# A change to a kernel

A Trainium2 kernel in Tile for eight cores. Each change is traced through the code before it is run; then its result is given, and at the end why.

## The inputs

From the reference program:

~~~python
kernel_name = 'mk_adaln_d1_jaxref_r4_1663d6'
~~~

The reference program's inputs, by name, type and shape, before any split over the cores:

~~~text
L0_attn_hidden_states: bfloat16 [2, 2048, 512]
L0_attn_in_proj_w: bfloat16 [2048, 512]
L0_attn_conv_w: bfloat16 [1024, 1, 4]
L0_attn_conv_b: bfloat16 [1024]
L0_attn_x_proj_w: bfloat16 [160, 1024]
L0_attn_dt_proj_w: bfloat16 [1024, 128]
L0_attn_dt_proj_b: bfloat16 [1024]
L0_attn_A_log: bfloat16 [1024, 16]
L0_attn_D: bfloat16 [1024]
L0_attn_out_proj_w: bfloat16 [512, 1024]
L0_ffn_factors: bfloat16 [8, 512, 512]
L0_ffn_bias: bfloat16 [512]
L0_c: bfloat16 [2, 512]
L0_wmod: bfloat16 [512, 3072]
~~~

## The kernel

This version passes the check below. Parts that the changes do not touch are left out, as marked.

~~~python
from contextlib import ExitStack
import numpy as np
import concourse.bass as bass
from concourse import mybir
BF = mybir.dt.bfloat16
F32 = mybir.dt.float32
AF = mybir.ActivationFunctionType
ALU = mybir.AluOpType
GROUPS = [list(range(8))]
W8 = ("core_a", "core_b", "hbm")
P = 128
NST = 16
EPS = 1e-5
NCH = 4
TC = 512
H = 256
NG = NCH * NST
WARM = 5
def input_shard_spec():
    return {
        "L0_attn_hidden_states": ("core_a", None, None),
        "L0_attn_x_proj_w": (None, W8),
        "L0_attn_dt_proj_w": (W8, None),
        "L0_attn_dt_proj_b": (W8,),
        "L0_attn_A_log": (W8, None),
        "L0_attn_D": (W8,),
        "L0_attn_out_proj_w": (None, W8),
        "L0_ffn_factors": (None, W8, None),
        "L0_wmod": (None, W8),
    }
def kernel(tc, ins, outs):
    nc = tc.nc
    x = ins["L0_attn_hidden_states"]
# ... lines 34 to 39 left out
    with ExitStack() as es:
        const = es.enter_context(tc.sbuf_pool(name="const", bufs=1))
        work = es.enter_context(tc.sbuf_pool(name="work", bufs=2))
        small = es.enter_context(tc.sbuf_pool(name="small", bufs=4))
        bcp = es.enter_context(tc.sbuf_pool(name="bcp", bufs=2))
        scp = es.enter_context(tc.sbuf_pool(name="scp", bufs=3))
        psm = es.enter_context(tc.psum_pool(name="psm", bufs=3))
        psb = es.enter_context(tc.psum_pool(name="psb", bufs=2))
        psy = es.enter_context(tc.psum_pool(name="psy", bufs=1))
# ... lines 49 to 51 left out
        def exchange(dst, src, **word):
            while open_colls:
                yield
            open_colls.append(1)
# ... lines 56 to 63 left out
        def gather(dst, src, pat="R p f -> S p R f"):
            return exchange(dst, src, repeat=pat)
        def a2a(dst, src, pat="R p S f -> S p R f"):
# ... lines 67 to 73 left out
        nc.scalar.activation(warm[:], zero1[:], AF.Silu)
        ones = const.tile([P, P], F32, name="ones")
        nc.gpsimd.memset(ones[:], 1.0)
        ident = const.tile([P, P], BF, name="ident")
        nc.gpsimd.affine_select(out=ident[:], in_=ones[:], pattern=[[1, P]], base=0, channel_multiplier=-1,
                                compare_op=ALU.is_equal, fill=0.0)
        cmod = const.tile([8, P], BF, name="cmod")
        nc.scalar.dma_start(out=cmod[:], in_=ins["L0_c"][:, :].rearrange("b (k p) -> (b k) p", p=P))
        wmod = bcp.tile([P, 4, 384], BF, name="wmod", tag="Ct")
        nc.sync.dma_start(out=wmod[:], in_=ins["L0_wmod"][:, :].rearrange("(k p) n -> p k n", p=P))
        convb = const.tile([8, P], BF, name="convb")
        nc.scalar.dma_start(out=convb[:], in_=ins["L0_attn_conv_b"][:].rearrange("(k p) -> k p", p=P))
        convw = const.tile([P, 8, 4], BF, name="convw")
        nc.scalar.dma_start(out=convw[:], in_=ins["L0_attn_conv_w"][:, :, :].rearrange("(k p) o t -> p k (o t)", p=P))
        winh = [bcp.tile([P, 4, 512], BF, name=f"winh{i}", tag="Bt") for i in range(2)]
        w_in = ins["L0_attn_in_proj_w"]
# ... lines 90 to 95 left out
        win = bcp.tile([P, 512], BF, name="win", tag="Ct")
        xr = [const.tile([P, 512], BF, name=f"xr{c}") for c in range(NCH)]
        def load_x(c):
            nc.sync.dma_start(out=xr[c][:], in_=x[0, bass.ds(q * P + c * TC, P), :])
        xh = const.tile([P, 512], BF, name="xh")
        nc.vector.memset(xh[:], 0.0)
        x4 = x[0].rearrange("(c t) h -> c t h", c=NCH)
# ... lines 103 to 107 left out
        nc.sync.dma_start(out=tab[:], in_=table_dram[bass.ds(pid, 1), :].rearrange("a b -> (a b)").partition_broadcast(P))
        for i in range(1, 4):
            load_wh(i)
        wxp0 = const.tile([P, P], BF, name="wxp0")
        nc.sync.dma_start(out=wxp0[:], in_=ins["L0_attn_x_proj_w"][0:P, :])
        wxp1 = const.tile([32, P], BF, name="wxp1")
        nc.sync.dma_start(out=wxp1[:], in_=ins["L0_attn_x_proj_w"][P:160, :])
        nc.sync.dma_start(out=win[:], in_=w_in[bass.ds(pid * P + 1024, P), :])
# ... lines 116 to 123 stand in the diff
        nc.sync.dma_start(out=dvec[:], in_=ins["L0_attn_D"][:].rearrange("(p o) -> p o", o=1))
        load_x(2)
        load_x(3)
        wout = const.tile([P, 4, P], BF, name="wout")
        nc.sync.dma_start(out=wout[:], in_=ins["L0_attn_out_proj_w"][:, :].rearrange("(k p) e -> p k e", p=P))
        biasr = const.tile([1, 512], BF, name="biasr")
        nc.sync.dma_start(out=biasr[:], in_=ins["L0_ffn_bias"][:].rearrange("(o e) -> o e", o=1))
        epst = const.tile([P, 1], F32, name="epst")
        nc.gpsimd.memset(epst[:], EPS)
        nhalf = const.tile([P, 1], F32, name="nhalf")
        nc.gpsimd.memset(nhalf[:], -0.5)
        onesb = const.tile([16, P], BF, name="onesb")
        S = [const.tile([P, 4, 2, H + 2], BF, name=f"S{g}") for g in range(2)]
        for g in range(2):
            nc.gpsimd.memset(S[g][:, :, :, 0:1], 0.0)
# ... lines 139 to 144 stand in the diff
            mvt = small.tile([P, 2], F32, name="mvt")
            nc.vector.bn_aggr(mvt[:rows], st[:rows])
            rs = small.tile([P, 1], F32, name="rs")
            if on_pool:
                ve = small.tile([P, 1], F32, name="ve")
                nc.gpsimd.tensor_tensor(out=ve[:rows], in0=mvt[:rows, 1:2], in1=epst[:rows], op=ALU.add)
                nc.gpsimd.tensor_tensor(out=rs[:rows], in0=ve[:rows], in1=nhalf[:rows], op=ALU.pow)
            else:
                lv = small.tile([P, 1], F32, name="ve")
                nc.scalar.activation(lv[:rows], mvt[:rows, 1:2], AF.Ln, bias=epst[:rows])
                nc.scalar.activation(rs[:rows], lv[:rows], AF.Exp, scale=-0.5)
            return mvt, rs
# ... lines 157 to 163 stand in the diff
        gmod = gather(modall[:], mods[:])
        next(gmod)
        def transpose_w(src, pool_, tag):
            tp = pool_.tile([P, 512], BF, name="tpw", tag=tag)
            for k in range(4):
                nc.tensor.transpose(tp[:, k * P:(k + 1) * P], src[:, k * P:(k + 1) * P], ident[:])
            return tp
        def make_wt(e):
            tp = transpose_w(winh[e // 4][:, e % 4, :], psy, "yp")
            if e % 2:
                nc.scalar.activation(WT[0][:, e, :], tp[:], AF.Copy)
            else:
                nc.vector.tensor_copy(WT[0][:, e, :], tp[:])
        ctp = psm.tile([P, 8], BF, name="ctp", tag="mm")
        nc.tensor.transpose(ctp[:], cmod[:], ident[0:8, 0:8])
        csil = const.tile([P, 8], BF, name="csil")
        nc.scalar.activation(csil[:], ctp[:], AF.Silu)
        cbp = psm.tile([P, 8], BF, name="cbp", tag="mm")
        nc.tensor.transpose(cbp[:], convb[:], ident[0:8, 0:8])
        cbt = const.tile([P, 8], F32, name="cbt")
        nc.vector.tensor_copy(cbt[:], cbp[:])
        modp = psm.tile([P, 3, 2], F32, name="modp", tag="mm")
# ... lines 186 to 193 left out
        xn0 = work.tile([P, 512], BF, name="xn0", bufs=1, tag="xn1")
        mv0 = const.tile([P, 2, 2], F32, name="mv0")
        for i, src in enumerate((xh, xr[0])):
# ... lines 197 to 202 left out
        nc.gpsimd.tensor_tensor(out=ve0[:], in0=mv0[:, :, 1], in1=epst[:].to_broadcast([P, 2]), op=ALU.add)
        rs0 = const.tile([P, 2], F32, name="rs0")
        nc.gpsimd.tensor_tensor(out=rs0[:], in0=ve0[:], in1=nhalf[:].to_broadcast([P, 2]), op=ALU.pow)
# ... lines 206 to 208 left out
        cdiag = work.tile([P, 32, P], BF, name="cdiag", tag="OR", bufs=1)
        def conv_diag(i):
            if i % 4 < 2:
                nc.vector.tensor_scalar(out=cdiag[:, i, :], in0=ident[:], scalar1=convwf[:, i:i + 1], scalar2=None, op0=ALU.mult)
            elif i % 4 == 2:
                nc.scalar.activation(cdiag[:, i, :], ident[:], AF.Copy, scale=convwf[:, i:i + 1])
            else:
                nc.gpsimd.tensor_tensor(out=cdiag[:, i, :], in0=ident[:], in1=convwf[:, i:i + 1].to_broadcast([P, P]), op=ALU.mult)
# ... lines 217 to 221 left out
        tx = psm.tile([P, 4, P], BF, name="tx", tag="mm")
        for k in range(4):
            nc.tensor.transpose(tx[:, k, :], xn0[:, k * P:(k + 1) * P], ident[:])
        th = psm.tile([P, 4, 12], BF, name="th", tag="po", bufs=1)
        for k in range(4):
            nc.tensor.transpose(th[:, k, :], xh[0:12, k * P:(k + 1) * P], ident[0:12, 0:12])
        XPT = const.tile([P, 8, 160], BF, name="XPT")
        xp_my = const.tile([P, 160], BF, name="xp_my")
        mv3 = modall[:].rearrange("p r (j b) -> p (r j) b", b=2)
        mtmp = const.tile([P, 24], F32, name="mtmp")
        nc.vector.tensor_scalar(out=mtmp[:], in0=mv3[:, :, 0], scalar1=tab[:, 0:1], scalar2=None, op0=ALU.mult)
        m = const.tile([P, 24], F32, name="m")
        nc.vector.scalar_tensor_tensor(out=m[:], in0=mv3[:, :, 1], scalar=tab[:, 1:2], in1=mtmp[:], op0=ALU.mult, op1=ALU.add)
        ca1 = const.tile([P, 4], F32, name="ca1")
        nc.vector.tensor_scalar(out=ca1[:], in0=m[:, 4:8], scalar1=1.0, scalar2=None, op0=ALU.add)
        sa, sb = m[:, 0:4], m[:, 12:16]
# ... lines 238 to 244 stand in the diff
                nc.scalar.activation(dst, src, AF.Identity, scale=ca1[:, k:k + 1], bias=sa[:, k:k + 1])
            else:
                nc.vector.tensor_scalar(out=dst, in0=src, scalar1=ca1[:, k:k + 1], scalar2=sa[:, k:k + 1], op0=ALU.mult, op1=ALU.add)
        h0 = hTs[(0,)]
        for k in range(4):
            modulate(k % 2, h0[:, k, 0, 3:w], tx[:, k, :], k)
            modulate(not k % 2, h0[:, k, :, 0:3], thv[:, k, 0:1, :], k)
        nc.vector.tensor_scalar(out=h0[:, :, 0, 0:3], in0=h0[:, :, 0, 0:3], scalar1=tab[:, 2:3], scalar2=None, op0=ALU.mult)
        pwarm = psy.tile([P, TC], F32, name="pwarm", tag="yp")
        for _ in range(WARM):
            nc.tensor.matmul(pwarm[:], lhsT=ident[:], rhs=xr[0][:], start=True, stop=True)
        UA, GA, DL, BC = [None] * NCH, [None] * NCH, [None] * NCH, [None] * NCH
        def deint(ap):
            return ap.rearrange("p t (j two) -> p t two j", two=2)
        def par_out(ap):
            return ap.rearrange("p t (two j) -> p t two j", two=2)
        def inproj(chs, e, ):
            nt = len(chs)
            pp = psm.tile([P, nt, w], F32, name="ph", tag="mm")
            for k in range(4):
                nc.tensor.matmul(pp[:], lhsT=WT[0][:, e, k * P:(k + 1) * P], rhs=hTs[chs][:, k, :, :], start=(k == 0), stop=(k == 3))
            return pp
        def evac_h(chs, e, pp, dve):
            hp = work.tile([P, len(chs), w], BF, name=f"hp{len(chs)}", bufs=3)
            if dve:
                nc.vector.tensor_copy(hp[:], pp[:])
            else:
                nc.scalar.activation(hp[:], pp[:], AF.Copy)
            return hp
        def conv(chs, e, hp, pool_, tag):
            pc = pool_.tile([P, len(chs), P], F32, name="pc", tag=tag)
            for t in range(4):
                nc.tensor.matmul(pc[:], lhsT=cdiag[:, e * 4 + t, :], rhs=hp[:, :, t:t + P], start=(t == 0), stop=(t == 3))
# ... lines 278 to 292 stand in the diff
            return t[:].rearrange("p r t f -> p r (t f)")
        def xproj(chs, u):
            nt = len(chs)
            dl = work.tile([P, nt * P], BF, name="dl", bufs=1)
            bc = work.tile([32, nt * P], BF, name="bc", bufs=1)
            pd = psm.tile([P, nt, P], F32, name="pd", tag="mm")
            for e in range(8):
                nc.tensor.matmul(pd[:], lhsT=XPT[:, e, 0:P], rhs=u[:, e], start=(e == 0), stop=(e == 7))
            pb = psm.tile([32, nt, P], F32, name="pb", tag="mm")
# ... lines 302 to 304 left out
            nc.scalar.activation(dl[:], pd[:].rearrange("p t f -> p (t f)"), AF.Copy)
            nc.scalar.activation(bc[:], pb[:].rearrange("p t f -> p (t f)"), AF.Copy)
            yield dl, bc
        def send_dl_bc(chs, dl, bc):
            nt = len(chs)
            DLt = recv_tile(nt, f"DL{chs[0]}")
            yield from gather(fl(DLt), dl[:])
            BCd = nc.dram_tensor(f"BC{chs[0]}", [32, nt * 2, 8, 64], BF)
            yield from gather(BCd[:, :, :, :], bc[:].rearrange("p (t j) -> p t j", j=64), "R p t j -> S p t R j")
            for t, c in enumerate(chs):
                DL[c] = DLt[:, :, t, :]
                BC[c] = BCd[:, 2 * t:2 * t + 2, :, :].rearrange("n t r j -> n t (r j)")
        def send_u(chs, u):
            Ut = recv_tile(len(chs), f"U{chs[0]}")
            yield from a2a(fl(Ut), fl(u))
            for t, c in enumerate(chs):
                UA[c] = Ut[:, :, t, :]
        def send_g(chs, gt):
            Gt = recv_tile(len(chs), f"G{chs[0]}")
            yield from a2a(fl(Gt), fl(gt))
            for t, c in enumerate(chs):
                GA[c] = Gt[:, :, t, :]
        def front_now(chs, u, raw, side):
# ... lines 328 to 330 left out
            for e in range(9):
                if e < 8:
                    hp = evac_h(chs, e, pps.pop(e), raw or e % 2 == 0)
# ... lines 334 to 340 left out
        c0, c1 = (0,), (1,)
        sts, xns = {}, {}
        gG = gather(WT[1][:], wt_my[:])
        gX = gather(XPT[:], xp_my[:])
        def ln_late(c, e):
            if e == 0:
                sts[c] = ln_stats(xr[c][:], P, True)
            else:
                xns[c] = work.tile([P, 512], BF, name=f"xn{c}", tag=f"xn{c % 2}", bufs=1)
                normalize(xr[c][:], P, xns[c][:], sts[c])
        def side0(e):
# ... lines 352 to 356 left out
            if e == 3:
                side0.tpx = psy.tile([P, 160], BF, name="tpx", tag="yp")
                nc.tensor.transpose(side0.tpx[:, 0:P], wxp0[:], ident[:])
                nc.tensor.transpose(side0.tpx[:, P:160], wxp1[:], ident[0:32, 0:32])
            if e == 5:
# ... lines 362 to 364 left out
                side0.tp = transpose_w(win, psy, "yp")
            if e == 7:
                nc.vector.tensor_copy(wt_my[:], side0.tp[:])
                run(gG)
        u0 = send_tile(1, "u0")
        next(gX)
        front_now(c0, u0, False, side0)
        ln_late(1, 0)
        ln_late(1, 1)
        xg = xproj(c0, u0)
        next(xg)
        dl, bc = next(xg)
        run(send_dl_bc(c0, dl, bc))
        run(send_u(c0, u0))
        tx1 = psm.tile([P, 4, P], BF, name="tx", tag="mm")
        for k in range(4):
            nc.tensor.transpose(tx1[:, k, :], xns[1][:, k * P:(k + 1) * P], ident[:])
        modulate(0, hTs[c1][:, 0, :, 0:3], thv[:, 0, 1:2, :], 0)
        for k in range(4):
            if k:
                modulate(0, hTs[c1][:, k, :, 0:3], thv[:, k, 1:2, :], k)
            modulate(1, hTs[c1][:, k, 0, 3:w], tx1[:, k, :], k)
        nc.vector.tensor_scalar(out=m[:, 16:20], in0=m[:, 16:20], scalar1=1.0, scalar2=None, op0=ALU.add)
        cb1 = m[:, 16:20]
        gvs = {}
        for nm, i0 in (("ga", 8), ("gb", 20)):
            g_ = m[:, i0:i0 + 4]
            sg = const.tile([P, 4], F32, name=nm + "s")
            nc.vector.tensor_scalar(out=sg[:], in0=g_, scalar1=0.0, scalar2=2.0, op0=ALU.is_ge, op1=ALU.mult)
            ab = const.tile([P, 4], F32, name=nm + "a")
            nc.vector.scalar_tensor_tensor(out=ab[:], in0=g_, scalar=-1.0, in1=g_, op0=ALU.mult, op1=ALU.max)
            nc.vector.tensor_scalar(out=ab[:], in0=ab[:], scalar1=0.25, scalar2=None, op0=ALU.max)
            gv = const.tile([P, 4], F32, name=nm + "v")
            nc.vector.scalar_tensor_tensor(out=gv[:], in0=sg[:], scalar=-1.0, in1=ab[:], op0=ALU.add, op1=ALU.mult)
            gvs[nm] = gv
        aneg = const.tile([P, NST], F32, name="aneg")
        tp = psm.tile([P, P], BF, name="tpd", tag="mm")
# ... lines 402 to 409 stand in the diff
        nc.vector.tensor_scalar(out=ddiag[:], in0=ident[:], scalar1=dvf[:], scalar2=None, op0=ALU.mult)
        def pview(ap):
            return ap.rearrange("p r (t j) -> p t r j", t=2)
# ... lines 413 to 430 stand in the diff
                yield
                nc.scalar.activation(e1[:], e1[:], AF.Ln, bias=1.0)
# ... lines 433 to 446 stand in the diff
            yield
        def side1(e):
            if e in (0, 1):
                ln_late(e + 2, 0)
            if e in (2, 3):
                ln_late(e, 1)
            if e >= 5:
                next(pg0)
        u1 = send_tile(1, "u1")
        pg0 = prep(0)
        front_now(c1, u1, True, side1)
        nc.scalar.preload_act_table_set("natural_log_exp_and_others")
        nc.scalar.activation(aneg[:], alog[:], AF.Exp)
        nc.vector.tensor_scalar(out=aneg[:], in0=aneg[:], scalar1=-1.0, scalar2=None, op0=ALU.mult)
        run(pg0)
# ... lines 462 to 468 stand in the diff
            nc.sync.dma_start(out=bs[:], in_=BC[c][0:16, 0, :])
            cs = small.tile([16, TC], BF, name="cs", bufs=1)
            nc.sync.dma_start(out=cs[:], in_=BC[c][16:32, 0, :])
            yield
            yield
            bcm = small.tile([16, TC], BF, name="bcm", bufs=1)
            nc.gpsimd.tensor_tensor(out=bcm[:], in0=bs[:], in1=cs[:], op=ALU.mult)
            pq = psm.tile([P, TC], F32, name="pq", tag="mm")
            yield
            nc.tensor.matmul(pq[:], lhsT=onesb[:], rhs=bcm[:], start=True, stop=True)
            q0 = work.tile([P, TC], BF, name="q0")
            nc.scalar.activation(q0[:], pq[:], AF.Copy)
            yield
            nc.gpsimd.tensor_tensor(out=q0[:], in0=q0[:], in1=d["dtu"][:, 0, :], op=ALU.mult)
            d["q0"] = q0
            yield
        def silu_run(*tiles):
            for t_ in tiles:
# ... lines 487 to 492 stand in the diff
            prev = None
            for k in range(5):
                cur = None
                if k < 4:
                    cur = psm.tile([P, nt, P], BF, name="tph", tag="mm")
                    for t, c in enumerate(chs):
                        nc.tensor.transpose(cur[:, t, :], xns[c][:, k * P:(k + 1) * P], ident[:])
                if k > 0:
                    modulate(1, hT[:, k - 1, :, 3:w], prev[:], k - 1)
                prev = cur
                yield
            u = send_tile(nt, f"u{chs[0]}")
            pps, hps, pcs = {}, {}, {}
            for e in range(10):
                if 1 <= e <= 8:
                    hps[e - 1] = evac_h(chs, e - 1, pps.pop(e - 1), False)
                if e >= 3:
                    evac_u(u, e - 3, pcs.pop(e - 3), False)
                if e < 8:
                    pps[e] = inproj(chs, e)
                if e >= 2:
                    pcs[e - 2] = conv(chs, e - 2, hps.pop(e - 2), psm, "mm")
# ... lines 515 to 522 stand in the diff
            yield
            yield
            dl, bc = next(xg)
            yield
            yield from send_dl_bc(chs, dl, bc)
            yield from send_u(chs, u)
        def send1():
            dl, bc = next(xg1)
# ... lines 531 to 563 stand in the diff
            WO, WF = WOF[:, 0:8], WOF[:, 8:12]
            yield from gather(WO, wo_my[:])
# ... lines 566 to 577 stand in the diff
            for row in gate_row("ga"):
                yield
            for e in range(8):
                nc.gpsimd.tensor_tensor(out=WO[:, e, :], in0=WO[:, e, :], in1=row[:], op=ALU.mult)
                yield
            fac = work.tile([64, 8, 512], BF, name="fac", tag="OR", bufs=1)
            nc.sync.dma_start(out=fac[:], in_=ins["L0_ffn_factors"][:, :, :].rearrange("r p e -> p r e"))
            for row in gate_row("gb"):
                yield
# ... lines 587 to 593 stand in the diff
            yield from gather(WFd[:, :, :], wf_my[:], "R p f -> S R p f")
            yield
            nc.sync.dma_start(out=WF, in_=WFd[:, :, :].rearrange("(k t) p e -> (t p) k e", t=2))
            yield
            br = const.tile([1, 512], BF, name="br")
            nc.vector.tensor_tensor(out=br[:], in0=biasr[:], in1=row[0:1, :], op=ALU.mult)
            for k in range(4):
                nc.gpsimd.tensor_tensor(out=WF[:, k, :], in0=WF[:, k, :], in1=row[:], op=ALU.mult)
                yield
            wts.update(br=br)
        def send_y(c):
            YR = work.tile([P, 8, P], BF, name="YR")
            chunk[c]["YR"] = YR
# ... lines 607 to 613 stand in the diff
            yield
            yield
            mvt, rs = ln_stats(po[:], P, True)
            nm = small.tile([P, 1], F32, name="nm")
            nc.gpsimd.tensor_tensor(out=nm[:], in0=mvt[:, 0:1], in1=rs[:], op=ALU.mult)
            nc.gpsimd.tensor_tensor(out=nm[:], in0=zero1[:], in1=nm[:], op=ALU.subtract)
            yield
            yield
            xn2 = work.tile([P, 512], BF, name="xn2", bufs=1)
            nc.scalar.activation(xn2[:], po[:], AF.Identity, scale=rs[:], bias=nm[:])
            yield
            yield
            h2 = work.tile([P, 4, P], BF, name="h2", bufs=1)
# ... lines 627 to 656 stand in the diff
                c, n = divmod(2 * k, NST)
                Bts[k] = bcp.tile([P, 2, 2, TC], BF, name="Bt", tag="Bt")
                nc.sync.dma_start(out=Bts[k][:], in_=BC[c][n:n + 2].partition_broadcast(P))
        def load_c(k):
            if 2 * k < NG:
                c, n = divmod(2 * k, NST)
                Cts[k] = bcp.tile([P, 2, 2, TC], BF, name="Ct", tag="Ct")
                nc.sync.dma_start(out=Cts[k][:], in_=BC[c][16 + n:18 + n].partition_broadcast(P))
        def exps(g):
            if g >= NG:
# ... lines 667 to 672 stand in the diff
            nc.scalar.activation(a2[:], d["dts"][:], AF.Exp, scale=aneg[:, n:n + 1])
            As[g] = (a01, a2)
        def input_b(g):
            if g >= NG:
                return
            c, n = divmod(g, NST)
            b = scp.tile([P, 2, TC], BF, name="b")
            nc.vector.tensor_tensor(out=b[:], in0=chunk[c]["dtu"][:], in1=Bts[g // 2][:, g % 2], op=ALU.mult)
            Bs[g] = b
        def input_p(g):
            if g >= NG:
                return
            b = Bs[g]
            pr = scp.tile([P, TC], BF, name="pr", bufs=2)
            nc.vector.tensor_tensor(out=pr[:], in0=As[g][0][:, 1, :], in1=b[:, 0, :], op=ALU.mult)
            pb2 = psb.tile([P, TC], F32, name="pb2")
            nc.tensor.matmul(pb2[:], lhsT=ident[:], rhs=b[:, 1, :], start=True, stop=False)
            nc.tensor.matmul(pb2[:], lhsT=ident[:], rhs=pr[:], start=False, stop=True)
            Bs[g] = pb2
        def scan(g):
            c, n = divmod(g, NST)
            s = S[n // 4 % 2]
            a2 = As[g][1]
            pb2 = Bs.pop(g)
            for bb in range(2):
                sl = slice(bb * H, (bb + 1) * H)
                nc.vector.tensor_tensor_scan(out=s[:, n % 4, bb, 1:H + 1], data0=a2[:, sl], data1=pb2[:, sl],
                                             initial=s[:, n % 4, bb, 0:1], op0=ALU.mult, op1=ALU.add)
        def outputs(g):
            c, n = divmod(g, NST)
            s = S[n // 4 % 2]
# ... lines 704 to 714 stand in the diff
                k = (g + 3) // 4 % 4
                nc.gpsimd.tensor_copy(S[k % 2][:, :, :, 0:1], carry[:, 4 * k:4 * k + 4])
            Zs[g] = z
        def accumulate(g):
            if g < 0 or g >= NG:
                return
            c, n = divmod(g, NST)
            d = chunk[c]
            if n == 0:
                yps[c] = psy.tile([P, 2, TC], F32, name="yp")
                for par in range(2):
                    nc.tensor.matmul(yps[c][:, par, :], lhsT=ddiag[:], rhs=d["U"][:, par], start=True, stop=False)
                nc.tensor.matmul(yps[c][:, 0, :], lhsT=ident[:], rhs=d["q0"][:], start=False, stop=False)
            z = Zs.pop(g)
            for par in (1, 0):
# ... lines 730 to 769 stand in the diff
                    tasks.append((rate, make()))
            exps(g + 3)
# ... lines 772 to 790 stand in the diff
            accumulate(g)
        finish_y(NCH - 1)
        run(send_y(NCH - 1))
        run(out_phase(NCH - 1))
~~~

## The check

Each version is built for the chip and then run in the instruction-level simulator with its race detector on. The run must end, and the outputs must be finite and agree with the reference within bounds. A version can fail by a data race, a semaphore race, a deadlock, NaN or inf, wrong values, a read of memory that it has not written, or a refusal by the build. The simulator fills memory that was never written with NaN and refuses most reads of bytes that still belong to an earlier tile. Tile gives a tile its slot at its first write; tiles of one tag take their slots in the order in which the code first writes them, while other ready work may be reordered; a deadlock over slots is found when the kernel is built.

## Change 1, to the kernel above

~~~diff
--- before.py
+++ after.py
@@ -116,8 +116,8 @@
         load_x(1)
         dtw = const.tile([P, P], BF, name="dtw")
         nc.sync.dma_start(out=dtw[:], in_=ins["L0_attn_dt_proj_w"][:, :])
-        dtb = const.tile([P, 1], BF, name="dtb")
-        nc.sync.dma_start(out=dtb[:], in_=ins["L0_attn_dt_proj_b"][:].rearrange("(p o) -> p o", o=1))
+        dtb = const.tile([1, P], BF, name="dtb")
+        nc.sync.dma_start(out=dtb[:], in_=ins["L0_attn_dt_proj_b"][:].rearrange("(o p) -> o p", o=1))
         alog = const.tile([P, NST], BF, name="alog")
         nc.sync.dma_start(out=alog[:], in_=ins["L0_attn_A_log"][:, :])
         dvec = const.tile([P, 1], BF, name="dvec")
@@ -139,6 +139,8 @@
         carry = const.tile([P, NST, 2, 1], BF, name="carry")
         nc.gpsimd.memset(carry[:], 0.0)
         nc.gpsimd.memset(onesb[:], 1.0)
+        onesr = const.tile([1, TC], BF, name="onesr")
+        nc.gpsimd.memset(onesr[:], 1.0)
         def ln_stats(src, rows, on_pool):
             st = small.tile([P, 6], F32, name="st")
             nc.vector.bn_stats(st[:rows], src)
@@ -157,7 +159,7 @@
         def normalize(src, rows, dst, st):
             nc.vector.tensor_scalar(out=dst, in0=src, scalar1=st[0][:rows, 0:1], scalar2=st[1][:rows],
                                     op0=ALU.subtract, op1=ALU.mult)
-        WT = [const.tile([P, 8, 512], BF, name=f"WT{a}") for a in range(2)]
+        WT = [work.tile([P, 8, 512], BF, name=f"WT{a}", tag=f"WT{a}", bufs=1) for a in range(2)]
         wt_my = work.tile([P, 512], BF, name="wt_my", tag="xn0", bufs=1)
         mods = const.tile([P, 6], F32, name="mods")
         modall = const.tile([P, 8, 6], F32, name="modall")
@@ -238,7 +240,8 @@
         w = P + 3
         hTs = {(0,): const.tile([P, 4, 1, w], BF, name="hT0"),
                (1,): const.tile([P, 4, 1, w], BF, name="hT1"),
-               (2, 3): const.tile([P, 4, 2, w], BF, name="hT2")}
+               (2,): const.tile([P, 4, 1, w], BF, name="hT2"),
+               (3,): const.tile([P, 4, 1, w], BF, name="hT3")}
         thv = th[:].rearrange("p k (c f) -> p k c f", f=3)
         def modulate(eng_scalar, dst, src, k):
             if eng_scalar:
@@ -278,15 +281,8 @@
             return pc
         def evac_u(u, e, pc, silu):
             nc.scalar.activation(par_out(u[:, e]), deint(pc[:]), AF.Silu if silu else AF.Identity, bias=cbt[:, e:e + 1])
-        def gate(chs, e):
-            pp = psm.tile([P, len(chs), P], F32, name="pg", tag="mm")
-            for k in range(4):
-                nc.tensor.matmul(pp[:], lhsT=WT[1][:, e, k * P:(k + 1) * P], rhs=hTs[chs][:, k, :, 3:w], start=(k == 0), stop=(k == 3))
-            return pp
-        def evac_g(gt, e, pp, silu):
-            nc.scalar.activation(par_out(gt[:, e]), deint(pp[:]), AF.Silu if silu else AF.Copy)
         def send_tile(nt, name):
-            return work.tile([P, 8, nt, P], BF, name=name, tag=f"ugs{nt}", bufs=2)
+            return work.tile([P, 8, nt, P], BF, name=name, tag=f"ugs{nt}", bufs=3 - nt)
         def recv_tile(nt, name):
             return const.tile([P, 8, nt, P], BF, name=name)
         def fl(t):
@@ -402,8 +398,6 @@
         nc.tensor.transpose(tp[:], dtw[:], ident[:])
         dtwt = const.tile([P, P], BF, name="dtwt")
         nc.vector.tensor_copy(dtwt[:], tp[:])
-        dtbf = const.tile([P, 1], F32, name="dtbf")
-        nc.vector.tensor_copy(dtbf[:], dtb[:])
         dvf = const.tile([P, 1], F32, name="dvf")
         nc.vector.tensor_copy(dvf[:], dvec[:])
         ddiag = const.tile([P, P], BF, name="ddiag")
@@ -413,18 +407,18 @@
         chunk = [dict() for _ in range(NCH)]
         def prep(c):
             d = chunk[c]
-            U = pview(UA[c])
+            while DL[c] is None:
+                yield
             DLv = pview(DL[c])
             dt = work.tile([P, 2, TC], F32, name="dt")
             e1 = work.tile([P, 2, TC], F32, name="e1", bufs=1)
-            for par in range(2):
+            def v_():
                 pd = psm.tile([P, TC], F32, name="pdt", tag="mm")
-                nc.tensor.matmul(pd[:], lhsT=dtwt[:], rhs=DLv[:, par], start=True, stop=True)
-                nc.scalar.activation(e1[:, par, :], pd[:], AF.Abs, bias=dtbf[:])
-                if c > 0:
-                    nc.scalar.activation(dt[:, par, :], pd[:], AF.Relu, bias=dtbf[:])
-                else:
-                    nc.vector.tensor_scalar(out=dt[:, par, :], in0=pd[:], scalar1=dtbf[:], scalar2=0.0, op0=ALU.add, op1=ALU.max)
+                nc.tensor.matmul(pd[:], lhsT=dtb[:], rhs=onesr[:], start=True, stop=False)
+                nc.tensor.matmul(pd[:], lhsT=dtwt[:], rhs=DLv[:, v_.par], start=False, stop=True)
+                return pd
+            for v_.par in range(2):
+                nc.scalar.activation(e1[:, v_.par, :], v_()[:], AF.Abs)
                 yield
             if c > 0:
                 nc.scalar.activation(e1[:], e1[:], AF.Exp, scale=-1.0)
@@ -433,14 +427,19 @@
                 yield
                 yield
                 yield
-                nc.vector.tensor_tensor(out=dt[:], in0=dt[:], in1=e1[:], op=ALU.add)
             else:
                 for par in range(2):
                     nc.scalar.activation(e1[:, par, :], e1[:, par, :], AF.Exp, scale=-1.0)
                     nc.scalar.activation(e1[:, par, :], e1[:, par, :], AF.Ln, bias=1.0)
-                    nc.vector.tensor_tensor(out=dt[:, par, :], in0=dt[:, par, :], in1=e1[:, par, :], op=ALU.add)
+            for v_.par in range(2):
+                nc.vector.scalar_tensor_tensor(out=dt[:, v_.par, :], in0=v_()[:], scalar=0.0, in1=e1[:, v_.par, :], op0=ALU.max, op1=ALU.add)
+                if c > 0:
+                    yield
             dts = work.tile([P, TC], F32, name="dts")
             nc.vector.tensor_tensor(out=dts[:], in0=dt[:, 0, :], in1=dt[:, 1, :], op=ALU.add)
+            while UA[c] is None:
+                yield
+            U = pview(UA[c])
             dtu = work.tile([P, 2, TC], BF, name="dtu")
             nc.vector.tensor_tensor(out=dtu[:].rearrange("p t (r j) -> p t r j", j=64), in0=dt[:].rearrange("p t (r j) -> p t r j", j=64), in1=U, op=ALU.mult)
             d.update(dt=dt, dts=dts, dtu=dtu, U=U)
@@ -462,7 +461,8 @@
         xg1 = xproj(c1, u1)
         next(xg1)
         for k in range(4):
-            modulate(0, hTs[(2, 3)][:, k, :, 0:3], thv[:, k, 2:4, :], k)
+            for c in (2, 3):
+                modulate(0, hTs[(c,)][:, k, :, 0:3], thv[:, k, c:c + 1, :], k)
         def prep_q0(c):
             d = chunk[c]
             bs = small.tile([16, TC], BF, name="bs", bufs=1)
@@ -487,6 +487,7 @@
                 f = t_[:].rearrange("p e t f -> p (e t f)")
                 nc.scalar.activation(f, f, AF.Silu)
             nc.scalar.preload_act_table_set("natural_log_exp_and_others")
+        raw = [()]
         def front(chs):
             nt = len(chs)
             hT = hTs[chs]
@@ -515,8 +516,8 @@
                 yield
             evac_u(u, 7, pcs.pop(7), False)
             yield
-            silu_run(graw, u)
-            graw_done.append(1)
+            silu_run(*raw[0], u)
+            raw[0] = ()
             yield
             xg = xproj(chs, u)
             next(xg)
@@ -531,33 +532,24 @@
             yield
             yield from send_dl_bc(c1, dl, bc)
             yield from send_u(c1, u1)
-        def gates01():
+        def gates(chs):
+            gt = send_tile(2, f"g{chs[0]}")
             for e in range(8):
-                gate01(e)
-                yield
-            while not graw_done:
-                yield
-            yield from send_g((0, 1), graw)
-        def gate_raw(gchs, gt):
-            prev = None
-            for e in range(9):
-                cur = gate(gchs, e) if e < 8 else None
-                if e > 0:
-                    evac_g(gt, e - 1, prev, False)
-                prev = cur
-                yield
-        def gates(gchs):
-            gt = send_tile(len(gchs), f"g{gchs[0]}")
-            yield from gate_raw(gchs, gt)
-            silu_run(gt)
-            yield
-            yield from send_g(gchs, gt)
+                pp = psm.tile([P, 2, P], F32, name="pg", tag="mm")
+                for t, c in enumerate(chs):
+                    for k in range(4):
+                        nc.tensor.matmul(pp[:, t, :], lhsT=WT[1][:, e, k * P:(k + 1) * P], rhs=hTs[(c,)][:, k, 0, 3:w], start=(k == 0), stop=(k == 3))
+                nc.scalar.activation(par_out(gt[:, e]), deint(pp[:]), AF.Copy)
+                yield
+            raw[0] = (gt,)
+            while raw[0]:
+                yield
+            yield from send_g(chs, gt)
         wts = {}
         def out_prep():
             tp = psm.tile([P, 512], BF, name="tpo", tag="mm")
             for k in range(4):
                 nc.tensor.transpose(tp[:, k * P:(k + 1) * P], wout[:, k, :], ident[:])
-            yield
             wo_my = work.tile([P, 512], BF, name="wo_my", tag="xn0", bufs=1)
             nc.scalar.activation(wo_my[:], tp[:], AF.Copy)
             WOF = const.tile([P, 12, 512], BF, name="WOF")
@@ -566,12 +558,14 @@
             wts.update(WO=WO, WF=WF)
             def gate_row(nm):
                 gv = gvs[nm]
+                dg = work.tile([P, 4, P], F32, name="dg", bufs=1)
+                for k in range(4):
+                    nc.gpsimd.tensor_tensor(out=dg[:, k, :], in0=ident[:], in1=gv[:, k:k + 1].to_broadcast([P, P]), op=ALU.mult)
+                    if k % 2:
+                        yield
                 rp = psm.tile([P, 512], F32, name="rp", tag="mm")
                 for k in range(4):
-                    dg = work.tile([P, P], F32, name="dg")
-                    nc.scalar.activation(dg[:], ident[:], AF.Copy, scale=gv[:, k:k + 1])
-                    nc.tensor.matmul(rp[:, k * P:(k + 1) * P], lhsT=ones[:], rhs=dg[:], start=True, stop=True)
-                yield
+                    nc.tensor.matmul(rp[:, k * P:(k + 1) * P], lhsT=ones[:], rhs=dg[:, k, :], start=True, stop=True)
                 row = work.tile([P, 512], BF, name=nm + "row", bufs=1)
                 nc.scalar.activation(row[:], rp[:], AF.Copy)
                 yield row
@@ -587,7 +581,6 @@
             pf = psm.tile([64, 512], F32, name="pf", tag="mm")
             for r in range(8):
                 nc.tensor.matmul(pf[:], lhsT=ident[0:64, 0:64], rhs=fac[:, r, :], start=(r == 0), stop=(r == 7))
-            yield
             wf_my = work.tile([64, 512], BF, name="wf_my", tag="xn0", bufs=1)
             nc.scalar.activation(wf_my[:], pf[:], AF.Copy, scale=float(8 ** -0.5))
             WFd = nc.dram_tensor("WFd", [8, 64, 512], BF)
@@ -607,7 +600,8 @@
             yield from a2a(YR[:], chunk[c]["ys"][:])
         def out_phase(c):
             YR = chunk[c]["YR"]
-            po = psm.tile([P, 512], F32, name="po", tag="po", bufs=1)
+            last = c == NCH - 1
+            po = psm.tile([P, 512], F32, name="po", tag="mm" if c == 1 else "po", bufs=3 if c == 1 else 1)
             nc.tensor.matmul(po[:], lhsT=ident[:], rhs=xr[c][:], start=True, stop=False)
             for e in range(8):
                 nc.tensor.matmul(po[:], lhsT=YR[:, e, :], rhs=wts["WO"][:, e, :], start=False, stop=(e == 7))
@@ -627,30 +621,28 @@
             tp = psm.tile([P, 4, P], BF, name="tp2", tag="mm")
             for k in range(4):
                 nc.tensor.transpose(tp[:, k, :], xn2[:, k * P:(k + 1) * P], ident[:])
-            yield
             for k in range(4):
-                nc.scalar.activation(h2[:, k, :], tp[:, k, :], AF.Identity, scale=cb1[:, k:k + 1], bias=sb[:, k:k + 1])
+                if last and k % 2:
+                    nc.vector.tensor_scalar(out=h2[:, k, :], in0=tp[:, k, :], scalar1=cb1[:, k:k + 1], scalar2=sb[:, k:k + 1], op0=ALU.mult, op1=ALU.add)
+                else:
+                    nc.scalar.activation(h2[:, k, :], tp[:, k, :], AF.Identity, scale=cb1[:, k:k + 1], bias=sb[:, k:k + 1])
             yield
             nc.tensor.matmul(po[:], lhsT=onesb[0:1, :], rhs=wts["br"][:], start=False, stop=False, skip_group_check=True)
             for k in range(4):
                 nc.tensor.matmul(po[:], lhsT=h2[:, k, :], rhs=wts["WF"][:, k, :], start=False, stop=(k == 3), skip_group_check=True)
             yield
             ot = work.tile([P, 512], BF, name="ot", bufs=1)
-            nc.scalar.activation(ot[:], po[:], AF.Copy)
-            OD = nc.dram_tensor(f"O{c}", [8, P, 512], BF)
-            yield from gather(OD[:, :, :], ot[:], "R p f -> S R p f")
+            if last:
+                nc.vector.tensor_copy(ot[:, 0:H], po[:, 0:H])
+                nc.scalar.activation(ot[:, H:TC], po[:, H:TC], AF.Copy)
+            else:
+                nc.scalar.activation(ot[:], po[:], AF.Copy)
+            OR = work.tile([P, 8, 512], BF, name="OR", tag=("OR", "WT0", "WT1", "OR")[c], bufs=1)
+            yield from gather(OR[:], ot[:])
             yield
             for b in range(2):
-                nc.sync.dma_start(out=out[b, c * TC:(c + 1) * TC, :].rearrange("(q p) h -> q p h", p=P), in_=OD[4 * b:4 * b + 4])
-            yield
-        graw = send_tile(2, "g01")
-        graw_done = []
-        def gate01(e):
-            pp = psm.tile([P, 2, P], F32, name="pg", tag="mm")
-            for t, chs in enumerate((c0, c1)):
-                for k in range(4):
-                    nc.tensor.matmul(pp[:, t, :], lhsT=WT[1][:, e, k * P:(k + 1) * P], rhs=hTs[chs][:, k, 0, 3:w], start=(k == 0), stop=(k == 3))
-            nc.scalar.activation(par_out(graw[:, e]), deint(pp[:]), AF.Copy)
+                nc.sync.dma_start(out=out[b, c * TC:(c + 1) * TC, :].rearrange("(q p) h -> p q h", p=P), in_=OR[:, 4 * b:4 * b + 4, :])
+            yield
         Bts, Cts, As, Bs, Zs, yps = {}, {}, {}, {}, {}, {}
         def load_b(k):
             if 2 * k < NG:
@@ -667,6 +659,7 @@
                 return
             c, n = divmod(g, NST)
             d = chunk[c]
+            assert "dt" in d, (g, [t[1].__name__ for t in tasks])
             a01 = scp.tile([P, 2, TC], BF, name="a01", bufs=5)
             nc.scalar.activation(a01[:], d["dt"][:], AF.Exp, scale=aneg[:, n:n + 1])
             a2 = scp.tile([P, TC], F32, name="a2", bufs=4)
@@ -704,11 +697,14 @@
             a01 = As.pop(g)[0]
             z = scp.tile([P, 2, TC], BF, name="z", bufs=4)
             Ct = Cts[g // 2]
-            nc.gpsimd.tensor_tensor(out=z[:, 1, :].rearrange("p (b h) -> p b h", b=2), in0=s[:, n % 4, :, 1:H + 1],
+            tail = g >= NG - 2
+            ez = nc.vector if tail else nc.gpsimd
+            ez.tensor_tensor(out=z[:, 1, :].rearrange("p (b h) -> p b h", b=2), in0=s[:, n % 4, :, 1:H + 1],
                                     in1=Ct[:, g % 2, 1, :].rearrange("p (b h) -> p b h", b=2), op=ALU.mult)
             w_ = scp.tile([P, 2, H], BF, name="w")
             nc.vector.tensor_tensor(out=w_[:], in0=a01[:, 0, :].rearrange("p (b h) -> p b h", b=2), in1=s[:, n % 4, :, 0:H], op=ALU.mult)
-            nc.gpsimd.tensor_tensor(out=z[:, 0, :], in0=w_[:].rearrange("p b h -> p (b h)"), in1=Ct[:, g % 2, 0, :], op=ALU.mult)
+            ez = nc.vector if g == NG - 1 else nc.gpsimd
+            ez.tensor_tensor(out=z[:, 0, :], in0=w_[:].rearrange("p b h -> p (b h)"), in1=Ct[:, g % 2, 0, :], op=ALU.mult)
             if n % 4 == 3 and c < NCH - 1:
                 nc.gpsimd.tensor_copy(carry[:, n - 3:n + 1], s[:, :, :, H:H + 1])
             if g % 4 == 1 and 4 <= g + 3 < NG:
@@ -730,40 +726,48 @@
                 nc.tensor.matmul(yps[c][:, par, :], lhsT=ident[:], rhs=z[:, par, :], start=False, stop=(n == NST - 1))
         def finish_y(c):
             ys = work.tile([P, 8, P], BF, name="ys", bufs=1)
-            nc.vector.tensor_tensor(out=ys[:].rearrange("p r (j t) -> p t r j", t=2), in0=yps[c][:].rearrange("p t (r j) -> p t r j", j=64), in1=pview(GA[c]), op=ALU.mult)
+            ysv = ys[:].rearrange("p r (j t) -> p t r j", t=2)
+            ypv = yps[c][:].rearrange("p t (r j) -> p t r j", j=64)
+            if c < NCH - 1:
+                nc.vector.tensor_tensor(out=ysv, in0=ypv, in1=pview(GA[c]), op=ALU.mult)
+            else:
+                for par in (1, 0):
+                    nc.vector.tensor_tensor(out=ysv[:, par], in0=ypv[:, par], in1=pview(GA[c])[:, par], op=ALU.mult)
             chunk[c]["ys"] = ys
         LAG = 3
         tasks = []
         TASKS = [
             (0, 2, lambda: prep_q0(0)),
             (0, 2, send1),
-            (1, lambda g: 2 if g < 4 or g > 14 else 1, lambda: front((2, 3))),
-            (3, lambda g: 1 if g < 12 else 2, gates01),
-            (4, 1, lambda: prep(1)),
-            (12, 1, lambda: prep_q0(1)),
-            (18, 1, out_prep),
+            (0, lambda g: 2 if g < 3 or g > 13 else 1, lambda: front((2,))),
+            (2, lambda g: 2 if g > 13 else 1, lambda: gates((0, 1))),
+            (3, 1, lambda: prep(1)),
+            (13, 1, lambda: prep_q0(1)),
+            (18, 1, lambda: prep(2)),
             (20, 1, lambda: send_y(0)),
-            (21, 1, lambda: prep(2)),
-            (24, 1, lambda: gates((2, 3))),
-            (28, 1, lambda: prep_q0(2)),
+            (19, 1, out_prep),
+            (18, lambda g: 2 if g < 20 or g > 32 else 1, lambda: front((3,))),
+            (22, 1, lambda: gates((2, 3))),
+            (29, 1, lambda: prep_q0(2)),
             (36, 1, lambda: send_y(1)),
-            (36, 1, lambda: prep(3)),
-            (38, 1, lambda: out_phase(0)),
-            (44, 1, lambda: prep_q0(3)),
-            (48, 1, lambda: out_phase(1)),
+            (35, 1, lambda: prep(3)),
+            (39, 1, lambda: out_phase(0)),
+            (45, 1, lambda: prep_q0(3)),
+            (47, 1, lambda: out_phase(1)),
             (52, 1, lambda: send_y(2)),
-            (56, 1, lambda: out_phase(2)),
+            (54, lambda g: 1 if g < 61 else 3, lambda: out_phase(2)),
         ]
         load_b(0)
         load_c(0)
         load_b(1)
         load_c(1)
-        for g in range(3):
-            exps(g)
-        for g in range(2):
-            input_b(g)
-            input_p(g)
+        exps(0)
+        exps(1)
+        input_b(0)
+        input_p(0)
+        input_b(1)
         load_b(2)
+        exps(2)
         for g in range(NG):
             for start, rate, make in TASKS:
                 if start == g:
@@ -772,19 +776,21 @@
             input_b(g + 2)
             if g % 2 == 1:
                 load_b((g + 1) // 2 + 2)
-            scan(g)
-            input_p(g + 2)
-            outputs(g)
-            if g % 2 == 1:
-                load_c(g // 2 + 2)
-            if g % NST == LAG and g > NST:
-                finish_y(g // NST - 1)
             accumulate(g - LAG)
             for t in list(tasks):
                 for _ in range(t[0](g) if callable(t[0]) else t[0]):
                     if next(t[1], "end") == "end":
                         tasks.remove(t)
                         break
+            scan(g)
+            if g == 0:
+                input_p(1)
+            input_p(g + 2)
+            outputs(g)
+            if g % 2 == 1:
+                load_c(g // 2 + 2)
+            if g % NST == LAG - 1 and g > NST:
+                finish_y(g // NST - 1)
         for t in tasks:
             run(t[1])
         for g in range(NG - LAG, NG):
~~~

### Trace

1. The hunks, in order.
 - `dtb` becomes a `[1, P]` row, and `onesr` `[1, 512]` is added.
 - `WT` moves to `work`, tags `WT0`/`WT1`, one slot each.
 - `hT2` splits into `(2,)` and `(3,)`.
 - `gate`/`evac_g` go. Tag `ugs2` drops to one slot; `ugs1` keeps two.
 - `prep` adds the bias by matmul, recomputes `pd` twice, and waits for `DL` and `UA`.
 - `raw` replaces `graw`, and `gates` is rewritten.
 - `out_prep` loses yields, and `dg` becomes `[P, 4, P]`.
 - `out_phase` puts `po` of chunk 1 under tag `mm`; `OR` in SBUF replaces DRAM `OD`.
 - An assert appears in `exps`. The tail moves to the vector engine, `finish_y` splits, and the task table and loop order change.

2. Bias. `lhsT=dtb[:]` is `[1,128]` and `rhs=onesr[:]` is `[1,512]`, giving `out[p,:] = dtb[p]` with `start=True, stop=False`. The `dtwt` matmul then adds with `start=False`. One fp32 bank is written, and the first matmul clears the written-bits, as the Trainium skill's PSUM page asks. `onesr` is memset before use. The result `max(pd,0) + ln(1+exp(-|pd|))` is softplus. `scalar_tensor_tensor` has one PSUM input (`pd`) and one SBUF input (`e1`). Closed.

3. Halos. `hTs[(c,)][:, k, :, 0:3]` is `[P,1,3]`, and `thv[:, k, c:c+1, :]` is `[P,1,3]`. Both chunks are written before `front`. Body columns 3..130 come from `front`'s `modulate`. Closed.

4. Does `front((2,))` consume `raw` after `gates((0,1))` fills it? `front` makes 5 calls for k and 10 for e; call 16 does `evac_u(u, 7, ...)` and call 17 does `silu_run`. With rate 2 for g<3, six calls end at g=2, so call 17 falls at g=13. `gates` starts at g=2, evacuates e=7 at g=9 and sets `raw[0]` at g=10. It is filled first. `finish_y(0)` is at g=18, and the gate exchange can be issued at g=13.

5. For the second pair, `front((3,))` makes calls 1-4 at g=18,19, call 5 at 20 and call 17 at g=32. `gates((2,3))` runs e=0 at g=22 and e=7 at g=29, and sets `raw` at 30. `hTs[(3,)]` is complete by g=20. The single `ugs2` slot needs `g0` sent, which the code does before g=22. `u3` takes `u1`'s slot, and `send1` has sent it. Closed.

6. Tag `OR`: order `cdiag`, `fac`, `OR(0)`, `OR(3)`. Could `pf` hold an `mm` slot while waiting for `fac`, itself waiting for convs placed later in `mm`? The last conv is `front((3,))` e=9, call 15, g=30. Let m be the yields in one exchange after issue. `out_prep` starts at g=19: `gate_row` takes 3 yields and the `WO` loop 8, so `fac` comes at call 12+m (g=30+m) and `pf` three calls later. All convs precede `pf`. `OR(1)` takes `WT0`, last read by `inproj` near g=28, and `OR(2)` takes `WT1`, last read by `gates` at g=29. Both are `[P, 8, 512]`. No cycle.

7. Output layout. `OR[p, q, h]` under the default `"R p f -> S p R f"` is the shape already gathered into `WT[1]`. The store with `(q p) h -> p q h` and `OR[:, 4*b:4*b+4, :]` writes the same rows as `OD[4*b:4*b+4]` did. Closed.

8. `po` of chunk 1 in `mm`: after it come `pq` of chunk 3 (g=48) and its own `tp2`, which fit beside it in three slots. `th`'s last read precedes any `po`. In the last phase, vector and scalar read one bank of `po`; Tile serializes engines on one bank. `dg` grows by 1 KiB per partition and `onesr` adds 1 KiB, while `ugs2` frees 4 KiB.

9. Loop order. `accumulate(g-3)` runs before `outputs(g)`, so three `z` tiles live in four slots. `a2` holds g..g+3 in four. `pb2(2)` is written after `scan(0)` frees a slot. `finish_y` at g=18, 34, 50 follows `accumulate(15)`, `(31)`, `(47)` and precedes the next chunk's `yp`. `q0` of chunk 1 is set at g=17, needed at 19; chunk 2 at 33, needed at 35; chunk 3 at 49, needed at 51. Closed.

10. Does `prep` meet `exps`? `exps(16)` is called at g=13. `prep(c>0)` needs 9 calls once `DL` is set: 2 for Abs, 1 for Exp, 3 for Ln and its waits, 2 for the adds, then the update. The lines inside `exchange` that fix m are left out. The old `prep(1)` read `UA[1]` at g=4, when `send1` had made at most 10 calls. It issues at call 2 and needs three exchanges, so 2+3m ≤ 10 and m ≤ 2; `next(gmod)` implies m ≥ 1. `DL[1]` is then set by call 6, g=2, so `prep(1)` finishes at g=11. `prep(2)` finds `DL[2]` by g=17 and finishes at 26, needed at 29. Both hold.

11. `prep(3)` is needed before g=45, when `exps(48)` runs ahead of the tasks. With m=1, the gate exchange of g=32 ends at g=33. `front((3,))` issues at call 21 (g=34) and sets `DL[3]` at call 23 (g=35). `prep(3)` then finishes at g=43, in time. With m=2 and the collective held through both yields, the gate exchange ends at g=34 after `front`'s turn, `DL[3]` is set at g=37, and the ninth call falls at g=45, after the assert. The printed lines do not exclude m=2, so this stays a possible build failure, not a shown one.

12. `wts["br"]` is read at `out_phase(0)`'s eighth call, g=46. With m=1, `front`'s sends end at g=36 (call 24). `out_prep` issues the `WFd` gather that trip or before and finishes near g=42. Even with m=2 the update lands by g=46, ahead of `out_phase` in the task list. Closed.

13. Tail. Vector takes over `z` products on SBUF operands. `finish_y(3)` splits by `par` with matching `[P, r, j]` views. `out_phase(2)` at rate 3 from g=61 finishes its exchange, so the closing `run` finds no held collective. Closed.

14. Weighing. Arithmetic, layouts, slots and tag orders close. The riskiest new access is `d["dt"]` of chunk 3 at g=45, closed by `DL[3]` being set at g=35 if an exchange yields once; two yields with the collective held through both would trip the assert at build. No fault is certain, so the forecast is a pass with that reservation.

Verdict before the run: it passes the check (chance of passing: 68 in 100).

### Result

The version passed the check.

## Why change 1 passed

A near version deadlocked:

~~~text
concourse.bass_interp.DeadlockException: Deadlock detected!
Tile po_2581 (needed by I-2582, InstMatmult from kernel.py::606) is waiting for a slot of tag 'po' (without tag= or offset=, a tile's tag is its name) of pool 'psm' (bufs=1); all of that tag's slots are held by po_2391.
Tile Ct_2674 (needed by I-2675, InstDMACopy from kernel.py::657) is waiting for a slot of tag 'Ct' (without tag= or offset=, a tile's tag is its name) of pool 'bcp' (bufs=2); all of that tag's slots are held by Ct_2536, Ct_2604.
If the tiles on a line above must be live at the same time, raise bufs= for their tag or give some of them another tag.
[cut]
~~~

From that version to this one:

~~~diff
--- before.py
+++ after.py
@@ -17,5 +17,4 @@
 NG = NCH * NST
 WARM = 5
-DBG = 1
 def input_shard_spec():
     return {
@@ -603,5 +602,5 @@
             YR = chunk[c]["YR"]
             last = c == NCH - 1
-            po = psm.tile([P, 512], F32, name="po", tag="po", bufs=1)
+            po = psm.tile([P, 512], F32, name="po", tag="mm" if c == 1 else "po", bufs=3 if c == 1 else 1)
             nc.tensor.matmul(po[:], lhsT=ident[:], rhs=xr[c][:], start=True, stop=False)
             for e in range(8):
@@ -661,4 +660,5 @@
             c, n = divmod(g, NST)
             d = chunk[c]
+            assert "dt" in d, (g, [t[1].__name__ for t in tasks])
             a01 = scp.tile([P, 2, TC], BF, name="a01", bufs=5)
             nc.scalar.activation(a01[:], d["dt"][:], AF.Exp, scale=aneg[:, n:n + 1])
@@ -752,5 +752,5 @@
             (36, 1, lambda: send_y(1)),
             (35, 1, lambda: prep(3)),
-            (41, 1, lambda: out_phase(0)),
+            (39, 1, lambda: out_phase(0)),
             (45, 1, lambda: prep_q0(3)),
             (47, 1, lambda: out_phase(1)),
@@ -773,5 +773,4 @@
                 if start == g:
                     tasks.append((rate, make()))
-            print("STEP", g, [t[2] if 0 else t[1].__name__ for t in tasks]) if DBG else 0
             exps(g + 3)
             input_b(g + 2)
~~~

The easiest place to break was the PSUM tile `po`, which `out_phase` holds across nine calls, from its first matmul to the copy into `ot`. The near version gave every chunk tag `po` with `bufs=1`. There chunk 0 started at g=41 at rate 1. Its call 8, with the `wts["br"]` and `WF` matmuls, fell at g=48 and its copy at g=49, yet chunk 1's first matmul was written at g=47. The message shows `po_2581`, needed by an `InstMatmult`, waiting for `po_2391`. These are likely chunks 1 and 0, and the waiting `Ct` tile is likely a consequence.

Two of the changed lines bear on that slot; the others drop a debug print and add the assert in `exps`. `tag="mm" if c == 1 else "po", bufs=3 if c == 1 else 1` takes chunk 1 off that slot. `(39, 1, lambda: out_phase(0))` puts chunk 0's copy at g=47, ahead of chunk 1 in the task list.

The retag also covers the next pair. Chunk 1 copies at g=55, while chunk 2 starts at g=54, so the earlier start alone would leave that overlap (not run).

The deciding rule comes from the message and the settled slot rule: a one-slot tag cannot serve a new tile while accesses to the old one are still to be issued behind it.

On a chip. No chip run of this version is shown, and a pass in the simulator leaves that open.

The trace in hindsight. Step 8 came nearest to the deciding place. It checked that chunk 1's `po` fits beside `pq` and `tp2` in `mm`, but did not count when chunk 0 frees `po` (g=47) or that chunk 1 overlaps chunk 2 (g=54 against 55), so it missed why the retag is there.

Steps 10 to 12 rested on the left-out lines of `exchange`. The pass settles step 11's open doubt: the assert in `exps` did not fire, so `d["dt"]` of chunk 3 existed by g=45. Step 12's wait for `br` is settled the same way, as `out_phase(0)` reads it at g=46.

To carry over. When a generator that holds a one-slot tile across yields is rescheduled, count the trip of its last access against the trip where the next user of that tag first writes, for each successive pair.
